# A change to a kernel

A Trainium2 kernel in raw Bass. Each change is traced through the code before it is run; then its result is given, and at the end why.

## The inputs

From the reference program:

~~~python
kernel_name = 'mk_seq_postln_d1_jaxref_r8_73e5c8'
~~~

The reference program's inputs, by name, type and shape:

~~~text
L0_attn_x: float32 [2, 1024, 256]
L0_attn_w_dkv: float32 [256, 64]
L0_attn_w_kr: float32 [256, 64]
L0_attn_w_uk: float32 [64, 2048]
L0_attn_w_uv: float32 [64, 2048]
L0_attn_w_dq: float32 [256, 192]
L0_attn_w_qr: float32 [192, 1024]
L0_attn_w_uq: float32 [192, 2048]
L0_attn_w_o: float32 [2048, 256]
L0_ffn_w1: float32 [682, 256]
L0_ffn_w3: float32 [682, 256]
L0_ffn_w2: float32 [256, 682]
~~~

## The kernel

This version passes the check below. Parts that the changes do not touch are left out, as marked.

~~~python
import math
from contextlib import ExitStack
import numpy as np
import concourse.bass as bass
from concourse import mybir
B, S, D = 2, 1024, 256
H, DR, DN, DV = 16, 64, 128, 128
KVR, QR = 64, 192
HID = 682
THETA = 10000.0
EPS = 1e-5
P = 128
QT = S // P
KT = S // P
KC = D // P
PAIRS = H // 2
HALF = S // 2
GROUPS = 4
HT = -(-HID // P)
LAST = HID - (HT - 1) * P
W = 3 * HT * D
PROB_UP = 2.0 ** 14
VAL_UP = 2.0 ** 8
TILES = 4 * 4
EXP0, PT0, LO0, PV0, OUT0, ROW0, Y0, STORED0 = 2, 4, 2, 1, 1, 1, 2, 1
def rope_tables():
    inv = np.float32(1.0) / np.float32(THETA) ** (np.arange(0, DR, 2, dtype=np.float32) / np.float32(DR))
    ang = np.arange(S, dtype=np.float32)[:, None] * inv[None, :].astype(np.float32)
    cos = np.cos(ang.astype(np.float64)).astype(np.float32).T
    sin = np.sin(ang.astype(np.float64)).astype(np.float32).T
    return np.ascontiguousarray(np.tile(cos, (4, 1))), np.ascontiguousarray(np.tile(sin, (4, 1)))
def build(nc, x, w_dkv, w_kr, w_uk, w_uv, w_dq, w_qr, w_uq, w_o, w1, w3, w2, cos, sin, out):
    F = mybir.dt.float32
    R = mybir.dt.float32r
    F16 = mybir.dt.float16
    I32 = mybir.dt.int32
    ALU = mybir.AluOpType
    ACT = mybir.ActivationFunctionType
    AX = mybir.AxisListType
    SCALE = 1.0 / math.sqrt(DR + DN)
    x_v = x.rearrange("b (t p) d -> b p t d", p=P)
    out_v = out.rearrange("b (t p) d -> b p t d", p=P)
    wo_v = w_o.rearrange("(h n) d -> n h d", n=DV)
    ternary = nc.dram_tensor("ternary", [P, W], F, kind="Internal").ap()
    ctx = ExitStack()
    with ctx:
        def sem(name):
            return ctx.enter_context(nc.semaphore(name))
        def sb(stack, name, shape, dt):
            return stack.enter_context(nc.sbuf_tensor(name, shape, dt))
# ... lines 51 to 53 left out
        def lay(start, *tensors):
            made, at = [], start
            for name, shape, dt in tensors:
                made.append(nc.alloc_sbuf_tensor_at(name, shape, dt, offset=base + at))
                at += -(-math.prod(shape[1:]) * (2 if dt == F16 else 4) // 64) * 64
            top[0] = max(top[0], at)
            return made, at
# ... lines 61 to 75 left out
        def rows_in(slot):
            return QO[:, slot:slot + 3:2, :].rearrange("p s (t d) -> p s t d", d=D)
        xr, res, x1, yo = rows_in(1), rows_in(5), rows_in(9), rows_in(13)
        def tok(rows, t):
            return rows[:, t // 4, t % 4, :]
        (Q_hi, Q_lo, probs), SHARED_AT = lay(
            HEAD_AT, ("Q_hi", [P, 2, S], R), ("Q_lo", [P, 2, S], R), ("probs", [P, 2, S], F))
        (TT,), _ = lay(HEAD_AT, ("TT", [P, W], R))
        (PT_hi, PT_lo), _ = lay(SHARED_AT, ("PT_hi", [P, 2, 2, KT, HALF], F16), ("PT_lo", [P, 2, 2, KT, HALF], F16))
        (xq, xT, tcos, tsin, wkv_raw, wkv, wdq, wdq_b), WORK_AT = lay(
            SHARED_AT, ("xq", [P, QT, D], F), ("xT", [P, KC, S], F), ("tcos", [P, S], F), ("tsin", [P, S], F),
            ("wkv_raw", [P, KC, P], F), ("wkv", [P, KC, P], F), ("wdq", [P, KC, QR], F),
            ("wdq_b", [P, KC, 2, QR - P], F))
# ... lines 89 to 91 left out
        (qmul,), _ = lay(MUL_AT, ("qmul", [P, 4, S], F))
        (Kf, kmul), _ = lay(MUL_AT, ("Kf", [P, S], F), ("kmul", [P, 2, S], F))
        (turned,), _ = lay(SHARED_AT, ("turned", [P, 2, S], F))
        (x1T_hi, x1T_lo, g_hi, g_lo), _ = lay(
            WORK_AT, ("x1T_hi", [P, KC, HALF], R), ("x1T_lo", [P, KC, HALF], R),
            ("g_hi", [P, HT, HALF], R), ("g_lo", [P, HT, HALF], R))
        act = QO[:, 0, :].rearrange("p (t q) -> p t q", t=2)
        gate = QO[:, 2, :].rearrange("p (t q) -> p t q", t=2)
        (wuq_a, wuq_b, wuk, wuv, wo, wqr), AT = lay(
            QO_AT, ("wuq_a", [P, H * DN], F), ("wuq_b", [QR - P, H * DN], F), ("wuk", [KVR, H * DN], F),
            ("wuv", [KVR, H * DV], F), ("wo", [P, H, D], F), ("wqr", [P, 2, H * DR], F))
        (ones, asum), AT = lay(AT, ("ones", [P, P], F), ("asum", [P, 4], F))
        assert AT <= HEAD_AT
        (tern,), AT = lay(HEAD_AT, ("tern", [P, W], R))
        (below,), AT = lay(AT, ("below", [P, HT * D], F))
        assert AT <= SHARED_AT
        (w13, w2n, wT), _ = lay(WORK_AT, ("w13", [P, 2, HT, D], F), ("w2n", [P, KC, HT * P], F), ("wT", [P, 2, 384], F))
        assert top[0] <= 4 * arena.shape[1], (top[0], 4 * arena.shape[1])
        Sa = ctx.enter_context(nc.psum_tensor("Sa", [P, S], F))
        Sb = ctx.enter_context(nc.psum_tensor("Sb", [P, S], F))
        Ta = ctx.enter_context(nc.psum_tensor("Ta", [P, HALF], F))
        Tb = ctx.enter_context(nc.psum_tensor("Tb", [P, HALF], F))
        Oa = ctx.enter_context(nc.psum_tensor("Oa", [P, HALF], F))
        Ob = ctx.enter_context(nc.psum_tensor("Ob", [P, HALF], F))
        SS, TS, OS = (Sa, Sb), (Ta, Tb), (Oa, Ob)
        SQ = (Sa[:, 0:HALF], Sa[:, HALF:S], Sb[:, 0:HALF], Sb[:, HALF:S])
        held = sem("held")
        const_ready = sem("const_ready")
        w_qk_in, w_o_in, w_qr_in, w_ff_in = sem("w_qk_in"), sem("w_o_in"), sem("w_qr_in"), sem("w_ff_in")
        pad_ready = sem("pad_ready")
        wt_ps, wt_sb = sem("wt_ps"), sem("wt_sb")
        prod_ps, prod_hi, prod_lo = sem("prod_ps"), sem("prod_hi"), sem("prod_lo")
        qr_hi, qr_lo = sem("qr_hi"), sem("qr_lo")
        ff_sum, ff_mean, ff_step = sem("ff_sum"), sem("ff_mean"), sem("ff_step")
        ff_tern, ff_ps, ff_sb, ff_out = sem("ff_tern"), sem("ff_ps"), sem("ff_sb"), sem("ff_out")
# ... lines 127 to 148 left out
        def hold(eng, s, value):
            eng.wait_ge(s, value)
            eng.sem_inc(held, 1)
        @block.sync
        def _(sp):
            sp.dma_start(wuq_a[:, :], w_uq[0:P, :]).then_inc(w_qk_in, 16)
            sp.dma_start(wuq_b[:, :], w_uq[P:QR, :]).then_inc(w_qk_in, 16)
            sp.dma_start(wuk[:, :], w_uk).then_inc(w_qk_in, 16)
            sp.dma_start(wuv[:, :], w_uv).then_inc(w_qk_in, 16)
            sp.dma_start(wo[:, :, :], wo_v).then_inc(w_o_in, 16)
            sp.wait_ge(pad_ready, 3)
            for i, w in enumerate((w1, w3)):
                sp.dma_start(w13[:, i, 0:HT - 1, :],
                             w[0:(HT - 1) * P, :].rearrange("(t p) d -> p t d", p=P)).then_inc(w_ff_in, 16)
                sp.dma_start(w13[0:LAST, i, HT - 1, :], w[(HT - 1) * P:HID, :]).then_inc(w_ff_in, 16)
            sp.dma_start(w2n[:, :, 0:HID], w2.rearrange("(t p) h -> p t h", p=P)).then_inc(w_ff_in, 16)
            sp.dma_start(wqr[:, 0, :], w_qr[0:P, :]).then_inc(w_qr_in, 16)
            sp.dma_start(wqr[0:64, 1, :], w_qr[P:QR, :]).then_inc(w_qr_in, 16)
            sp.dma_start(wqr[64:128, 1, :], w_qr[P:QR, :]).then_inc(w_qr_in, 16)
            with sp.Fori(0, B) as b:
                sp.wait_ge(pv_done, b * 2 * PAIRS + PV0)
                sp.dma_start(xq[:, :, :], x_v[b]).then_inc(proj_in, 16)
                for kc in range(KC):
                    sp.dma_start(wkv_raw[:, kc, 0:DR], w_kr[kc * P:(kc + 1) * P, :]).then_inc(proj_in, 16)
                    sp.dma_start(wkv_raw[:, kc, DR:P], w_dkv[kc * P:(kc + 1) * P, :]).then_inc(proj_in, 16)
                    sp.dma_start(wdq[:, kc, :], w_dq[kc * P:(kc + 1) * P, :]).then_inc(proj_in, 16)
                sp.dma_start(tcos[:, :], cos).then_inc(proj_in, 16)
                sp.dma_start(tsin[:, :], sin).then_inc(proj_in, 16)
                for g in range(GROUPS):
                    if g == 1:
                        hold(sp, y_ready, b * 2 + Y0)
                    if g == 3:
                        hold(sp, y_stored, b + STORED0)
                    for j in range(2):
                        sp.wait_ge(rope_sum, b * 2 * GROUPS + 2 * g + j + 1)
                        for s in range(4):
                            sp.dma_start(QO[32 * j:32 * j + 32, 4 * g + s, :],
                                         turned[32 * s:32 * s + 32, j, :]).then_inc(turned_out[j], 16)
                sp.wait_ge(q_split_lo, b * H + 4)
                for h in range(2):
                    sp.dma_start(xr[:, h, :, :], x_v[b][:, 4 * h:4 * h + 4, :]).then_inc(xr_in, 16)
                sp.wait_ge(ff_out, 16)
                sp.wait_ge(pt_ps, b * 2 * TILES * PAIRS + 2 * TILES * PAIRS + PT0)
                sp.dma_start(TT[:, :].bitcast(F), ternary).then_inc(tt_in, 16)
        @block.gpsimd
        def _(pool):
            nc.gpsimd.memset(ident[:, :], 0.0).then_inc(const_ready, 1)
            nc.gpsimd.memset(ones[:, :], 1.0).then_inc(const_ready, 1)
            nc.gpsimd.memset(minus_half[:, :], -0.5).then_inc(const_ready, 1)
            pool.wait_ge(const_ready, 3)
            nc.gpsimd.affine_select(out=ident[:, :], in_=ident[:, :], compare_op=ALU.not_equal, fill=1.0, base=0,
                                    pattern=[[-1, P]], channel_multiplier=1).then_inc(const_ready, 1)
            for i in range(2):
                nc.gpsimd.memset(w13[:, i, HT - 1, :], 0.0).then_inc(pad_ready, 1)
            nc.gpsimd.memset(w2n[:, :, HID:HT * P], 0.0).then_inc(pad_ready, 1)
            pool.sem_inc(y_stored, STORED0)
            with pool.Fori(0, B) as b:
                def split_low(tile, pair, a):
                    pool.wait_ge(q_split_hi, pair * 2 + a + 1)
                    nc.gpsimd.tensor_tensor(Q_lo[:, a, :], QO[:, tile, :], Q_hi[:, a, :].bitcast(F),
                                            ALU.subtract).then_inc(q_split_lo, 1)
                for g in range(GROUPS):
                    for j, op in enumerate((ALU.subtract, ALU.add)):
                        pool.wait_ge(rope_mul, b * 4 * GROUPS + 4 * g + j + 3)
                        if g >= 1:
                            pool.wait_ge(turned_out[j], b * 64 * GROUPS + 64 * g)
                        nc.gpsimd.tensor_tensor(turned[:, j, :], qmul[:, 2 * j, :], qmul[:, 2 * j + 1, :],
                                                op).then_inc(rope_sum, 1)
                    if g == 1:
                        for a in range(2):
                            split_low(a, b * PAIRS, a)
                def widen(group, h):
                    hold(pool, rden_ready, group + 1)
                    src = rden[:, h].rearrange("p a t -> p t a").unsqueeze(3).broadcast_to([P, 4, 2, KVR])
                    nc.gpsimd.tensor_scalar(rden_wide[:, :, :, :], src, 1.0, 1.0, ALU.mult,
                                            ALU.mult).then_inc(wide_ready, 1)
                def pair_pool(p, first, last):
                    pair = b * PAIRS + p
                    if not first:
                        widen(pair * 2 - 1, 1)
                    widen(pair * 2, 0)
                    if not last:
                        for a in range(2):
                            split_low(p * 2 + 2 + a, pair + 1, a)
                pair_pool(0, True, False)
                with pool.Fori(1, PAIRS - 1) as p:
                    pair_pool(p, False, False)
                pair_pool(PAIRS - 1, False, True)
                widen(b * PAIRS * 2 + 2 * PAIRS - 1, 1)
                def power(h, n):
                    pool.wait_ge(ln_step, n)
                    nc.gpsimd.tensor_tensor(rstd[:, 4 * h:4 * h + 4], ve[:, 4 * h:4 * h + 4], minus_half[:, :],
                                            ALU.pow).then_inc(ln_pow, 1)
                for h in range(2):
                    power(h, b * 4 + h + 1)
                for h in range(2):
                    for t in range(HT):
                        pool.wait_ge(ghi_done, b * 2 * HT + HT * h + t + 1)
                        nc.gpsimd.tensor_tensor(g_lo[:, t, :], gate[:, t % 2, :], g_hi[:, t, :].bitcast(F),
                                                ALU.subtract).then_inc(glo_done, 1)
                    power(h, b * 4 + 3 + h)
                    pool.wait_ge(y_ready, b * 2 + h + 1 + Y0)
                    nc.gpsimd.dma_start(out_v[b][:, 4 * h:4 * h + 4, :], yo[:, h, :, :]).then_inc(y_out, 16)
                pool.wait_ge(y_out, b * 32 + 32)
                pool.sem_inc(y_stored, 1)
        @block.scalar
        def _(act_):
            def copy(o, i, scale=1.0):
                return nc.scalar.activation(o, i, ACT.Copy, scale=scale)
            act_.sem_inc(exp_done, EXP0)
            act_.sem_inc(row_ready, ROW0)
            def weights_out(h):
                act_.wait_ge(wt_ps, h + 1)
                if h >= 2:
                    act_.wait_ge(prod_ps, h - 1)
                copy(wT[:, h % 2, :], TS[h % 2][:, 0:384]).then_inc(wt_sb, 1)
            def product_high(j):
                act_.wait_ge(prod_ps, 2 * j + 2)
                tile = 4 * (j // 2) + 2 + j % 2
                copy(Wq_hi[:, tile, :, :], OS[j % 2][:, 0:256].rearrange("p (c m) -> p c m", c=2)).then_inc(prod_hi, 1)
            weights_out(0)
            weights_out(1)
            for h in range(2, H):
                weights_out(h)
                if h % 2 == 0:
                    product_high(h // 2 - 1)
            product_high(PAIRS - 1)
            act_.wait_ge(w_qr_in, 48)
            for j in range(2):
                for c in range(2):
                    src = wqr[:, c, :].rearrange("p (g m two) -> p two g m", two=2, m=P)[:, j]
                    copy(Wq_hi[:, j::4, c, :], src).then_inc(qr_hi, 1)
            for n in range(9):
                act_.wait_ge(ff_ps, n + 1)
                copy(tern[:, n * HALF:(n + 1) * HALF], SQ[n % 4]).then_inc(ff_sb, 1)
            act_.wait_ge(ff_sb, 9)
            act_.dma_start(ternary, tern[:, :].bitcast(F)).then_inc(ff_out, 16)
            with act_.Fori(0, B) as b:
                for n in range(4):
                    act_.wait_ge(xT_ps, b * 4 + n + 1)
                    copy(xT[:, n % 2, n // 2 * HALF:(n // 2 + 1) * HALF], (Ta, Tb, Oa, Ob)[n][:, :]).then_inc(xT_sb, 1)
                act_.wait_ge(kv_ps, b + 1)
                copy(Kf[64:128, :], Sa[64:128, :]).then_inc(k_lat, 1)
                act_.wait_ge(cqa_ps, b + 1)
                copy(cq_hi[:, :], Sb[:, :], SCALE).then_inc(cq_hid, 1)
                act_.wait_ge(cqb_ps, b + 1)
                for n in range(2):
                    copy(cq_s[:, n * HALF:(n + 1) * HALF], TS[n][:, :], SCALE).then_inc(cq_hid, 1)
                act_.wait_ge(k_lat, b + 1)
                act_.wait_ge(k_step, b * 11 + 4)
                copy(K_hi[:, :], Kf[:, :]).then_inc(k_hi, 1)
                act_.wait_ge(v_ps, b + 1)
                copy(V_hi[:, :, :], Oa[:, :].rearrange("p (k c) -> p k c", k=KT)).then_inc(v_hi, 1)
                def split_high(tile, pair, a, free):
                    if free is not None:
                        act_.wait_ge(scores_ready, free)
                    copy(Q_hi[:, a, :], QO[:, tile, :]).then_inc(q_split_hi, 1)
                for g in range(GROUPS):
                    if g == 1:
# ... lines 308 to 310 left out
                    for i in range(2):
                        act_.wait_ge(q_ps, b * 4 * GROUPS + 4 * g + 3 + i)
                        for n in range(2):
                            for a in range(2):
                                bank = (TS, OS)[i][n]
                                copy(QO[64:128, 4 * g + 2 * i + a, n * HALF:(n + 1) * HALF],
                                     bank[64 * a:64 * a + 64, :]).then_inc(lat_out, 1)
                    if g == 1:
                        act_.wait_ge(ff_out, 16)
                        act_.wait_ge(lat_out, b * 8 * GROUPS + 8)
                        for j in range(2):
# ... lines 322 to 324 left out
                def exponent(tile, n):
                    act_.wait_ge(max_ready, tile + 1)
                    act_.wait_ge(pt_ps, tile * 2 + 2)
                    nc.scalar.activation(probs[:, n % 2, :], SS[n % 2][:, :], ACT.Exp, bias=nmax[:, n % 4:n % 4 + 1],
                                         accum_out=den[:, n // 8 % 2, n // 4 % 2, n % 4:n % 4 + 1]).then_inc(exp_done, 1)
                def transposed_high(tile, n):
                    for j in range(2):
                        act_.wait_ge(pt_ps, PT0 + tile * 2 + j + 1)
                        dst = PT_hi[:, n // 8, n // 4 % 2, 4 * j:4 * j + 4, n % 4 * P:n % 4 * P + P]
                        copy(dst, TS[j][:, :].rearrange("p (k q) -> p k q", k=4), PROB_UP).then_inc(pt_hi, 1)
                def row_out(group):
                    act_.wait_ge(row_ps, group + 1)
                    act_.wait_ge(out_ready, group + 1)
                    copy(rden_row[:, :], Ob[:, :]).then_inc(row_ready, 1)
                def pair_act(p, first, last):
                    pair = b * PAIRS + p
                    t0 = pair * TILES
                    for n in range(TILES):
                        if not (last and n == TILES - 1):
                            exponent(t0 + n + 1, n + 1)
                        transposed_high(t0 + n, n)
                        if n in (3, 11) and not (first and n == 3):
                            row_out(pair * 2 + (n // 8) - 1)
                        if n in (10, 14) and not last:
                            split_high(p * 2 + 2 + n // 12, pair + 1, n // 12, t0 + (12 if n == 10 else 16))
# ... lines 350 to 358 left out
                def x1_high(h):
                    act_.wait_ge(x1T_ps, b * 2 + h + 1)
                    for c in range(KC):
                        copy(x1T_hi[:, c, :], TS[c][:, :]).then_inc(x1T_hid, 1)
                for h in range(2):
                    x1_high(h)
                    for t in range(HT):
# ... lines 366 to 369 left out
                        bank = (Oa[:, :], Sa[:, 0:HALF])[t % 2]
                        nc.scalar.activation(act[:, t % 2, :], bank, ACT.Silu, scale=ffs[:, 0:1]).then_inc(silu_done, 1)
                        act_.wait_ge(gate_done, u + 1)
                        if h == 1 and t == 0:
                            act_.wait_ge(y_ps, b * 8 + 4)
                        copy(g_hi[:, t, :], gate[:, t % 2, :]).then_inc(ghi_done, 1)
        @block.vector
        def _(dve):
            dve.sem_inc(pt_lo, LO0)
            dve.sem_inc(out_ready, OUT0)
            dve.sem_inc(y_ready, Y0)
            def product_low(j):
                dve.wait_ge(prod_hi, j + 1)
                tile = 4 * (j // 2) + 2 + j % 2
                bank = OS[j % 2]
                nc.vector.tensor_tensor(Wq_lo[:, tile, :, :], bank[:, 0:256].rearrange("p (c m) -> p c m", c=2),
                                        Wq_hi[:, tile, :, :].bitcast(F), ALU.subtract)
                nc.vector.tensor_copy(Wvo[:, j, :], bank[:, 256:512]).then_inc(prod_lo, 1)
            ff = (w13[:, 0, :, :].rearrange("p t d -> p (t d)"), w13[:, 1, :, :].rearrange("p t d -> p (t d)"),
                  w2n[:, :, :].rearrange("p t h -> p (t h)"))
            def absolute_sums():
                dve.wait_ge(w_ff_in, 80)
                dve.wait_ge(pad_ready, 3)
                for i in range(3):
                    nc.vector.tensor_reduce(asum[:, i:i + 1], ff[i], AX.X, ALU.add,
                                            apply_absolute_value=True).then_inc(ff_sum, 1)
            def ternary_scales():
                dve.wait_ge(ff_mean, 1)
                nc.vector.tensor_scalar(ffs[:, 0:3], Sa[:, 0:3], 1.0 / (HID * D), None, ALU.mult).then_inc(ff_step, 1)
                dve.wait_ge(ff_step, 1)
                nc.vector.tensor_scalar(ffs[:, 3:6], ffs[:, 0:3], 0.5, None, ALU.mult).then_inc(ff_step, 1)
                nc.vector.tensor_tensor(ffs[:, 6:7], ffs[:, 1:2], ffs[:, 2:3], ALU.mult).then_inc(ff_step, 1)
                dve.wait_ge(ff_step, 3)
            def ternary_weight(i):
                if i:
                    dve.wait_ge(ff_tern, i)
                nc.vector.tensor_scalar(below[:, :], ff[i], -1.0, ffs[:, 3 + i:4 + i], ALU.mult, ALU.is_gt).then_inc(ff_step, 1)
                dve.wait_ge(ff_step, 4 + i)
                nc.vector.scalar_tensor_tensor(ff[i], ff[i], ffs[:, 3 + i:4 + i], below[:, :], ALU.is_gt,
                                               ALU.subtract).then_inc(ff_tern, 1)
            for j in range(5):
                product_low(j)
            absolute_sums()
            product_low(5)
            ternary_scales()
            product_low(6)
            ternary_weight(0)
            product_low(7)
            ternary_weight(1)
            ternary_weight(2)
            for j in range(2):
                for c in range(2):
                    dve.wait_ge(qr_hi, 2 * j + c + 1)
                    src = wqr[:, c, :].rearrange("p (g m two) -> p two g m", two=2, m=P)[:, j]
                    nc.vector.tensor_tensor(Wq_lo[:, j::4, c, :], src, Wq_hi[:, j::4, c, :].bitcast(F),
                                            ALU.subtract).then_inc(qr_lo, 1)
            with dve.Fori(0, B) as b:
                dve.wait_ge(proj_in, b * 144 + 144)
# ... lines 428 to 430 left out
                for a in range(2):
                    nc.vector.tensor_copy(wdq_b[:, :, a, :], wdq[:, :, P:QR]).then_inc(w_small, 1)
                K0 = b * 11
                dve.wait_ge(kv_ps, b + 1)
                nc.vector.tensor_tensor(kmul[0:64, 0, :], Sa[0:64, :], tcos[0:64, :], ALU.mult)
                nc.vector.tensor_tensor(kmul[32:64, 1, :], Sa[0:32, :], tsin[0:32, :], ALU.mult).then_inc(k_step, 1)
                nc.vector.tensor_tensor(kmul[0:32, 1, :], Sa[32:64, :], tsin[32:64, :], ALU.mult).then_inc(k_step, 1)
                dve.wait_ge(k_step, K0 + 2)
                nc.vector.tensor_tensor(Kf[0:32, :], kmul[0:32, 0, :], kmul[0:32, 1, :], ALU.subtract).then_inc(k_step, 1)
                nc.vector.tensor_tensor(Kf[32:64, :], kmul[32:64, 0, :], kmul[32:64, 1, :], ALU.add).then_inc(k_step, 1)
                dve.wait_ge(cq_hid, b * 3 + 1)
                nc.vector.scalar_tensor_tensor(cq_lo[:, :], Sb[:, :], SCALE, cq_hi[:, :].bitcast(F), ALU.mult,
                                               ALU.subtract).then_inc(cq_lod, 1)
                dve.wait_ge(cq_hid, b * 3 + 3)
                for n in range(2):
                    low = cq_s[64:128, n * HALF:(n + 1) * HALF]
                    nc.vector.scalar_tensor_tensor(low, TS[n][64:128, :], SCALE, low.bitcast(F), ALU.mult,
                                                   ALU.subtract).then_inc(cq_lod, 1)
                dve.wait_ge(k_lat, b + 1)
                nc.vector.tensor_reduce(vscale[64:128, 0:1], Kf[64:128, :], AX.X, ALU.max,
                                        apply_absolute_value=True).then_inc(k_step, 1)
                dve.wait_ge(k_step, K0 + 5)
                nc.vector.tensor_scalar(vscale[64:128, 1:2], vscale[64:128, 0:1], 1e-30, None, ALU.max).then_inc(k_step, 1)
                dve.wait_ge(k_step, K0 + 6)
                nc.vector.tensor_scalar(vscale[64:128, 0:1].bitcast(I32), vscale[64:128, 1:2].bitcast(I32),
                                        0x7F800000, None, ALU.bitwise_and).then_inc(k_step, 1)
                dve.wait_ge(k_step, K0 + 7)
                nc.vector.reciprocal(vscale[64:128, 2:3], vscale[64:128, 0:1]).then_inc(k_step, 1)
# ... lines 459 to 477 left out
                def maximum(tile, n):
                    dve.wait_ge(scores_ready, tile + 1)
                    nc.vector.tensor_reduce(nmax[:, n % 4:n % 4 + 1], SS[n % 2][:, :], AX.X, ALU.max,
                                            negate=True).then_inc(max_ready, 1)
                def transposed_low(tile, n):
                    for j in range(2):
                        dve.wait_ge(pt_hi, tile * 2 + j + 1)
                        place = (slice(None), n // 8, n // 4 % 2, slice(4 * j, 4 * j + 4), slice(n % 4 * P, n % 4 * P + P))
                        nc.vector.scalar_tensor_tensor(PT_lo[place], TS[j][:, :].rearrange("p (k q) -> p k q", k=4),
                                                       PROB_UP, PT_hi[place], ALU.mult, ALU.subtract).then_inc(pt_lo, 1)
                def reciprocal(group, h):
                    dve.wait_ge(exp_done, EXP0 + group * 8 + 8)
                    nc.vector.reciprocal(rden[:, h], den[:, h]).then_inc(rden_ready, 1)
                def normalise(group, pair_row, h):
                    dve.wait_ge(pv_done, PV0 + group + 1)
                    dve.wait_ge(row_ready, ROW0 + group + 1)
                    nc.vector.scalar_tensor_tensor(QO[:, pair_row, h * HALF:(h + 1) * HALF], Oa[:, :], vscale[:, 3:4],
                                                   rden_row[:, :], ALU.mult, ALU.mult).then_inc(out_ready, 1)
# ... lines 496 to 517 left out
                def statistics(t, n):
                    nc.vector.bn_stats(stats[:, t, :], tok(res, t)).then_inc(att_res, 1)
                    hold(dve, att_res, n + 2)
                    nc.vector.bn_aggr(mv[:, t, :], stats[:, t, :]).then_inc(att_res, 1)
                def add_eps(h, n):
                    dve.wait_ge(att_res, n)
                    nc.vector.tensor_scalar(ve[:, 4 * h:4 * h + 4], mv[:, 4 * h:4 * h + 4, 1], EPS, None,
                                            ALU.add).then_inc(ln_step, 1)
                A0 = b * 48
                def attention_rows(h):
                    for t in range(4 * h, 4 * h + 4):
                        dve.wait_ge(att_ps, b * 8 + t + 1)
                        nc.vector.tensor_tensor(tok(res, t), SQ[t % 4][:, 0:D], tok(xr, t), ALU.add).then_inc(att_res, 1)
                        dve.wait_ge(att_res, A0 + 3 * t + 1)
                        statistics(t, A0 + 3 * t)
                    add_eps(h, A0 + 12 * h + 12)
                def first_norm(h):
                    dve.wait_ge(ln_pow, b * 4 + h + 1)
                    for t in range(4 * h, 4 * h + 4):
                        nc.vector.tensor_scalar(tok(x1, t), tok(res, t), mv[:, t, 0:1], rstd[:, t:t + 1],
                                                ALU.subtract, ALU.mult).then_inc(x1_ready, 1)
# ... lines 539 to 542 left out
                def x1_low(h):
                    for c in range(KC):
                        dve.wait_ge(x1T_hid, b * 4 + 2 * h + c + 1)
                        nc.vector.tensor_tensor(x1T_lo[:, c, :], TS[c][:, :], x1T_hi[:, c, :].bitcast(F),
                                                ALU.subtract).then_inc(x1T_lod, 1)
                def gates(h):
                    for t in range(HT):
                        u = b * 2 * HT + HT * h + t
                        dve.wait_ge(silu_done, u + 1)
                        if HT * h + t >= 2:
                            dve.wait_ge(glo_done, u - 1)
                        bank = (Ob[:, :], Sa[:, HALF:S])[t % 2]
                        nc.vector.tensor_tensor(gate[:, t % 2, :], bank, act[:, t % 2, :], ALU.mult).then_inc(gate_done, 1)
                def results(h):
                    for t in range(4 * h, 4 * h + 4):
                        n = A0 + 24 + 3 * t
                        dve.wait_ge(y_ps, b * 8 + t + 1)
                        nc.vector.scalar_tensor_tensor(tok(res, t), SQ[2 + t % 2][:, 0:D], ffs[:, 6:7],
                                                       tok(x1, t), ALU.mult, ALU.add).then_inc(att_res, 1)
                        dve.wait_ge(att_res, n + 1)
                        statistics(t, n)
# ... lines 564 to 578 left out
        def _(pe):
            mm = nc.tensor.matmul
            pe.sem_inc(pt_ps, PT0)
            pe.sem_inc(pv_done, PV0)
            pe.wait_ge(const_ready, 4)
            pe.wait_ge(w_qk_in, 64)
            def turn_weights(h):
                if h >= 2:
                    pe.wait_ge(wt_sb, h - 1)
                bank, cols = TS[h % 2], slice(h * DN, (h + 1) * DN)
                nc.tensor.transpose(bank[:, 0:128], wuq_a[:, cols], ident[:, :])
                nc.tensor.transpose(bank[:, 128:192], wuq_b[:, cols], ident[0:64, 0:64])
                nc.tensor.transpose(bank[:, 192:256], wuq_b[:, cols], ident[0:64, 0:64])
                nc.tensor.transpose(bank[:, 256:320], wuk[:, cols], ident[0:64, 0:64])
                nc.tensor.transpose(bank[:, 320:384], wuv[:, cols], ident[0:64, 0:64]).then_inc(wt_ps, 1)
            def weight_products(h):
                pe.wait_ge(wt_sb, h + 1)
                j, a = h // 2, h % 2
                if a == 0 and j >= 2:
                    pe.wait_ge(prod_lo, j - 1)
                w, bank = wT[:, a, :], OS[j % 2]
                mm(bank[:, 64 * a:64 * a + 64], w[:, 0:128], w[:, 256:320], start=True, stop=True)
                mm(bank[:, 128 + 64 * a:192 + 64 * a], w[:, 128:256], w[:, 256:320], start=True, stop=True)
                mm(bank[64 * a:64 * a + 64, 256:512], w[:, 320:384], wo[:, h, :], start=True, stop=True).then_inc(prod_ps, 1)
            turn_weights(0)
            turn_weights(1)
            pe.wait_ge(w_o_in, 16)
            for h in range(H):
                weight_products(h)
                if h == 11:
                    pe.wait_ge(ff_sum, 3)
                    mm(Sa[:, 0:3], ones[:, :], asum[:, 0:3], start=True, stop=True).then_inc(ff_mean, 1)
                if h + 2 < H:
                    turn_weights(h + 2)
            for n in range(9):
                pe.wait_ge(ff_tern, n // 3 + 1)
                if n >= 4:
                    pe.wait_ge(ff_sb, n - 3)
                for k in range(4):
                    i = 4 * (n % 3) + k
                    if n < 6:
                        src = w13[:, n // 3, i % HT, i // HT * P:i // HT * P + P]
                    else:
                        src = w2n[:, i % KC, i // KC * P:i // KC * P + P]
                    last = nc.tensor.transpose(SQ[n % 4][:, k * P:(k + 1) * P], src, ident[:, :])
                last.then_inc(ff_ps, 1)
            pe.wait_ge(qr_lo, 4)
            pe.wait_ge(prod_lo, PAIRS)
            pe.wait_ge(ff_sb, 9)
            with pe.Fori(0, B) as b:
                pe.wait_ge(proj_in, b * 144 + 144)
                for n in range(4):
# ... lines 631 to 635 left out
                def project(outs, lhs, signal):
                    for n in range(2):
                        if signal is kv_ps:
                            pe.wait_ge(xT_sb, b * 4 + 2 * n + 2)
                        for kc in range(KC):
                            last = mm(outs[n], lhs(kc), xT[:, kc, n * HALF:(n + 1) * HALF],
                                      start=(kc == 0), stop=(kc == KC - 1))
                    last.then_inc(signal, 1)
                project((Sa[:, 0:HALF], Sa[:, HALF:S]), lambda kc: wkv[:, kc, :], kv_ps)
                pe.wait_ge(y_ready, b * 2 + Y0)
                project((Sb[:, 0:HALF], Sb[:, HALF:S]), lambda kc: wdq[:, kc, 0:P], cqa_ps)
                project((Ta[:, :], Tb[:, :]), lambda kc: wdq_b[:, kc, :, :], cqb_ps)
                def turn_values():
                    hold(pe, k_step, b * 11 + 10)
                    for k in range(KT):
                        last = nc.tensor.transpose(Oa[:, k * KVR:(k + 1) * KVR], kmul[64:128, 0, k * P:(k + 1) * P],
                                                   ident[64:128, 64:128])
                    last.then_inc(v_ps, 1)
                for g in range(GROUPS):
                    for j in range(4):
                        if g == 0 and j == 0:
                            pe.wait_ge(k_lat, b + 1)
# ... lines 658 to 680 left out
                        last.then_inc(q_ps, 1)
                def scores(tile, n, pair):
                    a, q = n // 4 % 2, (n // 8 * 4 + n % 4) * P
                    if n in (0, 4):
                        pe.wait_ge(q_split_lo, pair * 2 + a + 1)
                    pe.wait_ge(exp_done, tile + 1)
                    bank = SS[n % 2]
                    for k, (w, c) in enumerate(((Q_hi, K_hi), (Q_hi, K_lo), (Q_lo, K_hi))):
                        for m in range(2):
                            last = mm(bank[:, m * HALF:(m + 1) * HALF], w[:, a, q:q + P], c[:, m * HALF:(m + 1) * HALF],
                                      start=(k == 0), stop=(k == 2))
                    last.then_inc(scores_ready, 1)
                def transpose_probs(tile, n):
                    pe.wait_ge(exp_done, EXP0 + tile + 1)
                    for j in range(2):
                        pe.wait_ge(pt_lo, tile * 2 + j + 1)
                        for k in range(4):
                            last = nc.tensor.transpose(TS[j][:, k * P:(k + 1) * P],
                                                       probs[:, n % 2, (4 * j + k) * P:(4 * j + k + 1) * P], ident[:, :])
                        last.then_inc(pt_ps, 1)
                def values(group, h, k):
                    if k == 0:
                        pe.wait_ge(pt_lo, LO0 + group * 16 + 16)
                        pe.wait_ge(out_ready, group + 1)
                    for i, (v, pt) in enumerate(((V_hi, PT_hi), (V_lo, PT_hi), (V_hi, PT_lo))):
                        for a in range(2):
                            last = mm(Oa[64 * a:64 * a + 64, :], v[:, k, :], pt[:, h, a, k, :],
                                      start=(k == 0 and i == 0), stop=(k == KT - 1 and i == 2))
                    if k == KT - 1:
                        last.then_inc(pv_done, 1)
                def sums_to_rows(group):
                    pe.wait_ge(wide_ready, group + 1)
                    pe.wait_ge(row_ready, group + 1)
                    for t in range(4):
                        last = nc.tensor.transpose(Ob[:, t * P:(t + 1) * P], rden_wide[:, t], ident[:, :])
                    last.then_inc(row_ps, 1)
                def pair_pe(p, first, last):
                    pair = b * PAIRS + p
                    t0 = pair * TILES
                    for n in range(TILES):
                        if not (last and n >= TILES - 2):
                            scores(t0 + n + 2, (n + 2) % TILES, pair + (n + 2) // TILES)
                        transpose_probs(t0 + n, n)
                        if not (first and n < 8):
                            values(pair * 2 + n // 8 - 1, 1 - n // 8, n % 8)
                            if n % 8 == 2:
                                sums_to_rows(pair * 2 + n // 8 - 1)
# ... lines 728 to 750 left out
                def turn_x1(h):
                    pe.wait_ge(x1_ready, b * 8 + 4 * h + 4)
                    if h:
                        pe.wait_ge(x1T_lod, b * 4 + 2)
                    else:
                        pe.wait_ge(pt_lo, LO0 + b * 2 * TILES * PAIRS + 2 * TILES * PAIRS)
                    for c in range(KC):
                        for t in range(4):
                            last = nc.tensor.transpose(TS[c][:, t * P:(t + 1) * P],
                                                       tok(x1, 4 * h + t)[:, c * P:(c + 1) * P], ident[:, :])
                    last.then_inc(x1T_ps, 1)
# ... lines 762 to 806 left out
_INS = ['L0_attn_x', 'L0_attn_w_dkv', 'L0_attn_w_kr', 'L0_attn_w_uk', 'L0_attn_w_uv', 'L0_attn_w_dq',
        'L0_attn_w_qr', 'L0_attn_w_uq', 'L0_attn_w_o', 'L0_ffn_w1', 'L0_ffn_w3', 'L0_ffn_w2']
def kernel(**inputs):
# ... lines 810 to 815 left out
    for name, a in given:
        a = np.ascontiguousarray(a)
        arrays[name] = a
        args.append(nc.dram_tensor(name, a.shape, mybir.dt.from_np(a.dtype), kind="ExternalInput").ap())
    args.append(nc.dram_tensor("out_dram", (B, S, D), mybir.dt.float32, kind="ExternalOutput").ap())
# ... lines 821 to 824 left out
~~~

## The check

Each version is built for the chip and then run in the instruction-level simulator with its race detector on. The run must end, and the outputs must be finite and agree with the reference within bounds. A version can fail by a data race, a semaphore race, a deadlock, NaN or inf, wrong values, a read of memory that it has not written, or a refusal by the build. The simulator fills memory that was never written with NaN and refuses most reads of bytes that still belong to an earlier tile.

## Change 1, to the kernel above

~~~diff
--- before.py
+++ after.py
@@ -105,7 +105,9 @@
         (tern,), AT = lay(HEAD_AT, ("tern", [P, W], R))
         (below,), AT = lay(AT, ("below", [P, HT * D], F))
         assert AT <= SHARED_AT
-        (w13, w2n, wT), _ = lay(WORK_AT, ("w13", [P, 2, HT, D], F), ("w2n", [P, KC, HT * P], F), ("wT", [P, 2, 384], F))
+        (w13, w2n, wT, AT_sb), _ = lay(
+            WORK_AT, ("w13", [P, 2, HT, D], F), ("w2n", [P, KC, HT * P], F), ("wT", [P, 2, QR + 2 * KVR], F),
+            ("AT", [P, 2, 2, P], F))
         assert top[0] <= 4 * arena.shape[1], (top[0], 4 * arena.shape[1])
         Sa = ctx.enter_context(nc.psum_tensor("Sa", [P, S], F))
         Sb = ctx.enter_context(nc.psum_tensor("Sb", [P, S], F))
@@ -115,12 +117,16 @@
         Ob = ctx.enter_context(nc.psum_tensor("Ob", [P, HALF], F))
         SS, TS, OS = (Sa, Sb), (Ta, Tb), (Oa, Ob)
         SQ = (Sa[:, 0:HALF], Sa[:, HALF:S], Sb[:, 0:HALF], Sb[:, HALF:S])
+        FF = (SQ[2], SQ[3], Ta[:, :], Tb[:, :])
         held = sem("held")
         const_ready = sem("const_ready")
-        w_qk_in, w_o_in, w_qr_in, w_ff_in = sem("w_qk_in"), sem("w_o_in"), sem("w_qr_in"), sem("w_ff_in")
+        w_qk_in = (sem("w_qk_in0"), sem("w_qk_in1"))
+        w_o_in = (sem("w_o_in0"), sem("w_o_in1"), sem("w_o_in2"))
+        w_qr_in, w_ff_in = sem("w_qr_in"), sem("w_ff_in")
         pad_ready = sem("pad_ready")
         wt_ps, wt_sb = sem("wt_ps"), sem("wt_sb")
-        prod_ps, prod_hi, prod_lo = sem("prod_ps"), sem("prod_hi"), sem("prod_lo")
+        prod_ps, at_sb, wvo_sb, back_ps = sem("prod_ps"), sem("at_sb"), sem("wvo_sb"), sem("back_ps")
+        prod_hi, prod_lo = sem("prod_hi"), sem("prod_lo")
         qr_hi, qr_lo = sem("qr_hi"), sem("qr_lo")
         ff_sum, ff_mean, ff_step = sem("ff_sum"), sem("ff_mean"), sem("ff_step")
         ff_tern, ff_ps, ff_sb, ff_out = sem("ff_tern"), sem("ff_ps"), sem("ff_sb"), sem("ff_out")
@@ -151,17 +157,25 @@
             eng.sem_inc(held, 1)
         @block.sync
         def _(sp):
-            sp.dma_start(wuq_a[:, :], w_uq[0:P, :]).then_inc(w_qk_in, 16)
-            sp.dma_start(wuq_b[:, :], w_uq[P:QR, :]).then_inc(w_qk_in, 16)
-            sp.dma_start(wuk[:, :], w_uk).then_inc(w_qk_in, 16)
-            sp.dma_start(wuv[:, :], w_uv).then_inc(w_qk_in, 16)
-            sp.dma_start(wo[:, :, :], wo_v).then_inc(w_o_in, 16)
+            def absorbed_weights(part, heads):
+                cols = slice(heads[0] * DN, heads[1] * DN)
+                sp.dma_start(wuq_a[:, cols], w_uq[0:P, cols]).then_inc(w_qk_in[part], 16)
+                sp.dma_start(wuq_b[:, cols], w_uq[P:QR, cols]).then_inc(w_qk_in[part], 16)
+                sp.dma_start(wuk[:, cols], w_uk[:, cols]).then_inc(w_qk_in[part], 16)
+                sp.dma_start(wuv[:, cols], w_uv[:, cols]).then_inc(w_qk_in[part], 16)
+            def output_weights(part, heads):
+                sp.dma_start(wo[:, heads[0]:heads[1], :], wo_v[:, heads[0]:heads[1], :]).then_inc(w_o_in[part], 16)
+            absorbed_weights(0, (0, 4))
+            output_weights(0, (0, 4))
+            absorbed_weights(1, (4, H))
+            output_weights(1, (4, 8))
             sp.wait_ge(pad_ready, 3)
             for i, w in enumerate((w1, w3)):
                 sp.dma_start(w13[:, i, 0:HT - 1, :],
                              w[0:(HT - 1) * P, :].rearrange("(t p) d -> p t d", p=P)).then_inc(w_ff_in, 16)
                 sp.dma_start(w13[0:LAST, i, HT - 1, :], w[(HT - 1) * P:HID, :]).then_inc(w_ff_in, 16)
             sp.dma_start(w2n[:, :, 0:HID], w2.rearrange("(t p) h -> p t h", p=P)).then_inc(w_ff_in, 16)
+            output_weights(2, (8, H))
             sp.dma_start(wqr[:, 0, :], w_qr[0:P, :]).then_inc(w_qr_in, 16)
             sp.dma_start(wqr[0:64, 1, :], w_qr[P:QR, :]).then_inc(w_qr_in, 16)
             sp.dma_start(wqr[64:128, 1, :], w_qr[P:QR, :]).then_inc(w_qr_in, 16)
@@ -261,28 +275,50 @@
                 act_.wait_ge(wt_ps, h + 1)
                 if h >= 2:
                     act_.wait_ge(prod_ps, h - 1)
-                copy(wT[:, h % 2, :], TS[h % 2][:, 0:384]).then_inc(wt_sb, 1)
+                copy(wT[:, h % 2, :], TS[h % 2][:, 0:QR + 2 * KVR]).then_inc(wt_sb, 1)
+            def products_out(j):
+                act_.wait_ge(prod_ps, 2 * j + 2)
+                if j >= 2:
+                    act_.wait_ge(back_ps, j - 1)
+                bank = OS[j % 2]
+                copy(AT_sb[:, j % 2, 0, :], bank[:, 0:P])
+                copy(AT_sb[:, j % 2, 1, :].rearrange("p (c r) -> p c r", c=2),
+                     bank[:, P:QR].unsqueeze(1).broadcast_to([P, 2, QR - P])).then_inc(at_sb, 1)
             def product_high(j):
-                act_.wait_ge(prod_ps, 2 * j + 2)
+                act_.wait_ge(back_ps, j + 1)
                 tile = 4 * (j // 2) + 2 + j % 2
-                copy(Wq_hi[:, tile, :, :], OS[j % 2][:, 0:256].rearrange("p (c m) -> p c m", c=2)).then_inc(prod_hi, 1)
+                copy(Wq_hi[:, tile, :, :], SQ[j % 2][:, 0:256].rearrange("p (c m) -> p c m", c=2)).then_inc(prod_hi, 1)
+            ff = (w13[:, 0, :, :].rearrange("p t d -> p (t d)"), w13[:, 1, :, :].rearrange("p t d -> p (t d)"),
+                  w2n[:, :, :].rearrange("p t h -> p (t h)"))
+            def absolute_sum(i):
+                if i == 0:
+                    act_.wait_ge(w_ff_in, 80)
+                    act_.wait_ge(pad_ready, 3)
+                else:
+                    act_.wait_ge(ff_sum, i)
+                nc.scalar.activation(below[:, :], ff[i], ACT.Abs, accum_out=asum[:, i:i + 1]).then_inc(ff_sum, 1)
             weights_out(0)
             weights_out(1)
-            for h in range(2, H):
-                weights_out(h)
-                if h % 2 == 0:
+            for h in range(H):
+                if h % 2:
+                    products_out(h // 2)
+                elif h:
                     product_high(h // 2 - 1)
+                if h in (7, 8, 9):
+                    absolute_sum(h - 7)
+                if h + 2 < H:
+                    weights_out(h + 2)
             product_high(PAIRS - 1)
+            for n in range(9):
+                act_.wait_ge(ff_ps, n + 1)
+                copy(tern[:, n * HALF:(n + 1) * HALF], FF[n % 4]).then_inc(ff_sb, 1)
+            act_.wait_ge(ff_sb, 9)
+            act_.dma_start(ternary, tern[:, :].bitcast(F)).then_inc(ff_out, 16)
             act_.wait_ge(w_qr_in, 48)
             for j in range(2):
                 for c in range(2):
                     src = wqr[:, c, :].rearrange("p (g m two) -> p two g m", two=2, m=P)[:, j]
                     copy(Wq_hi[:, j::4, c, :], src).then_inc(qr_hi, 1)
-            for n in range(9):
-                act_.wait_ge(ff_ps, n + 1)
-                copy(tern[:, n * HALF:(n + 1) * HALF], SQ[n % 4]).then_inc(ff_sb, 1)
-            act_.wait_ge(ff_sb, 9)
-            act_.dma_start(ternary, tern[:, :].bitcast(F)).then_inc(ff_out, 16)
             with act_.Fori(0, B) as b:
                 for n in range(4):
                     act_.wait_ge(xT_ps, b * 4 + n + 1)
@@ -379,23 +415,17 @@
             dve.sem_inc(out_ready, OUT0)
             dve.sem_inc(y_ready, Y0)
             def product_low(j):
+                dve.wait_ge(prod_ps, 2 * j + 2)
+                nc.vector.tensor_copy(Wvo[:, j, :], OS[j % 2][:, 256:512]).then_inc(wvo_sb, 1)
                 dve.wait_ge(prod_hi, j + 1)
                 tile = 4 * (j // 2) + 2 + j % 2
-                bank = OS[j % 2]
-                nc.vector.tensor_tensor(Wq_lo[:, tile, :, :], bank[:, 0:256].rearrange("p (c m) -> p c m", c=2),
-                                        Wq_hi[:, tile, :, :].bitcast(F), ALU.subtract)
-                nc.vector.tensor_copy(Wvo[:, j, :], bank[:, 256:512]).then_inc(prod_lo, 1)
+                nc.vector.tensor_tensor(Wq_lo[:, tile, :, :], SQ[j % 2][:, 0:256].rearrange("p (c m) -> p c m", c=2),
+                                        Wq_hi[:, tile, :, :].bitcast(F), ALU.subtract).then_inc(prod_lo, 1)
             ff = (w13[:, 0, :, :].rearrange("p t d -> p (t d)"), w13[:, 1, :, :].rearrange("p t d -> p (t d)"),
                   w2n[:, :, :].rearrange("p t h -> p (t h)"))
-            def absolute_sums():
-                dve.wait_ge(w_ff_in, 80)
-                dve.wait_ge(pad_ready, 3)
-                for i in range(3):
-                    nc.vector.tensor_reduce(asum[:, i:i + 1], ff[i], AX.X, ALU.add,
-                                            apply_absolute_value=True).then_inc(ff_sum, 1)
             def ternary_scales():
                 dve.wait_ge(ff_mean, 1)
-                nc.vector.tensor_scalar(ffs[:, 0:3], Sa[:, 0:3], 1.0 / (HID * D), None, ALU.mult).then_inc(ff_step, 1)
+                nc.vector.tensor_scalar(ffs[:, 0:3], Sb[:, 0:3], 1.0 / (HID * D), None, ALU.mult).then_inc(ff_step, 1)
                 dve.wait_ge(ff_step, 1)
                 nc.vector.tensor_scalar(ffs[:, 3:6], ffs[:, 0:3], 0.5, None, ALU.mult).then_inc(ff_step, 1)
                 nc.vector.tensor_tensor(ffs[:, 6:7], ffs[:, 1:2], ffs[:, 2:3], ALU.mult).then_inc(ff_step, 1)
@@ -407,16 +437,12 @@
                 dve.wait_ge(ff_step, 4 + i)
                 nc.vector.scalar_tensor_tensor(ff[i], ff[i], ffs[:, 3 + i:4 + i], below[:, :], ALU.is_gt,
                                                ALU.subtract).then_inc(ff_tern, 1)
-            for j in range(5):
+            for j in range(PAIRS):
                 product_low(j)
-            absolute_sums()
-            product_low(5)
-            ternary_scales()
-            product_low(6)
-            ternary_weight(0)
-            product_low(7)
-            ternary_weight(1)
-            ternary_weight(2)
+                if j == 4:
+                    ternary_scales()
+                if j >= 5:
+                    ternary_weight(j - 5)
             for j in range(2):
                 for c in range(2):
                     dve.wait_ge(qr_hi, 2 * j + c + 1)
@@ -581,36 +607,34 @@
             pe.sem_inc(pt_ps, PT0)
             pe.sem_inc(pv_done, PV0)
             pe.wait_ge(const_ready, 4)
-            pe.wait_ge(w_qk_in, 64)
             def turn_weights(h):
+                if h in (0, 4):
+                    pe.wait_ge(w_qk_in[h // 4], 64)
                 if h >= 2:
                     pe.wait_ge(wt_sb, h - 1)
                 bank, cols = TS[h % 2], slice(h * DN, (h + 1) * DN)
                 nc.tensor.transpose(bank[:, 0:128], wuq_a[:, cols], ident[:, :])
                 nc.tensor.transpose(bank[:, 128:192], wuq_b[:, cols], ident[0:64, 0:64])
-                nc.tensor.transpose(bank[:, 192:256], wuq_b[:, cols], ident[0:64, 0:64])
-                nc.tensor.transpose(bank[:, 256:320], wuk[:, cols], ident[0:64, 0:64])
-                nc.tensor.transpose(bank[:, 320:384], wuv[:, cols], ident[0:64, 0:64]).then_inc(wt_ps, 1)
+                nc.tensor.transpose(bank[:, 192:256], wuk[:, cols], ident[0:64, 0:64])
+                nc.tensor.transpose(bank[:, 256:320], wuv[:, cols], ident[0:64, 0:64]).then_inc(wt_ps, 1)
             def weight_products(h):
+                if h in (0, 4, 8):
+                    pe.wait_ge(w_o_in[h // 4], 16)
                 pe.wait_ge(wt_sb, h + 1)
                 j, a = h // 2, h % 2
                 if a == 0 and j >= 2:
+                    pe.wait_ge(at_sb, j - 1)
+                    pe.wait_ge(wvo_sb, j - 1)
+                w, bank = wT[:, a, :], OS[j % 2]
+                mm(bank[64 * a:64 * a + 64, 0:QR], w[:, 192:256], w[:, 0:QR], start=True, stop=True)
+                mm(bank[64 * a:64 * a + 64, 256:512], w[:, 256:320], wo[:, h, :], start=True, stop=True).then_inc(prod_ps, 1)
+            def turn_products(j):
+                pe.wait_ge(at_sb, j + 1)
+                if j >= 2:
                     pe.wait_ge(prod_lo, j - 1)
-                w, bank = wT[:, a, :], OS[j % 2]
-                mm(bank[:, 64 * a:64 * a + 64], w[:, 0:128], w[:, 256:320], start=True, stop=True)
-                mm(bank[:, 128 + 64 * a:192 + 64 * a], w[:, 128:256], w[:, 256:320], start=True, stop=True)
-                mm(bank[64 * a:64 * a + 64, 256:512], w[:, 320:384], wo[:, h, :], start=True, stop=True).then_inc(prod_ps, 1)
-            turn_weights(0)
-            turn_weights(1)
-            pe.wait_ge(w_o_in, 16)
-            for h in range(H):
-                weight_products(h)
-                if h == 11:
-                    pe.wait_ge(ff_sum, 3)
-                    mm(Sa[:, 0:3], ones[:, :], asum[:, 0:3], start=True, stop=True).then_inc(ff_mean, 1)
-                if h + 2 < H:
-                    turn_weights(h + 2)
-            for n in range(9):
+                nc.tensor.transpose(SQ[j % 2][:, 0:P], AT_sb[:, j % 2, 0, :], ident[:, :])
+                nc.tensor.transpose(SQ[j % 2][:, P:2 * P], AT_sb[:, j % 2, 1, :], ident[:, :]).then_inc(back_ps, 1)
+            def turn_ternary(n):
                 pe.wait_ge(ff_tern, n // 3 + 1)
                 if n >= 4:
                     pe.wait_ge(ff_sb, n - 3)
@@ -620,11 +644,26 @@
                         src = w13[:, n // 3, i % HT, i // HT * P:i // HT * P + P]
                     else:
                         src = w2n[:, i % KC, i // KC * P:i // KC * P + P]
-                    last = nc.tensor.transpose(SQ[n % 4][:, k * P:(k + 1) * P], src, ident[:, :])
+                    last = nc.tensor.transpose(FF[n % 4][:, k * P:(k + 1) * P], src, ident[:, :])
                 last.then_inc(ff_ps, 1)
-            pe.wait_ge(qr_lo, 4)
-            pe.wait_ge(prod_lo, PAIRS)
-            pe.wait_ge(ff_sb, 9)
+            turn_weights(0)
+            turn_weights(1)
+            for h in range(H):
+                weight_products(h)
+                if h == 9:
+                    pe.wait_ge(ff_sum, 3)
+                    mm(Sb[:, 0:3], ones[:, :], asum[:, 0:3], start=True, stop=True).then_inc(ff_mean, 1)
+                if h % 2 == 0 and h:
+                    turn_products(h // 2 - 1)
+                if h + 2 < H:
+                    turn_weights(h + 2)
+                if h == 14:
+                    for n in range(2):
+                        turn_ternary(n)
+            turn_products(PAIRS - 1)
+            for n in range(2, 9):
+                turn_ternary(n)
+            pe.wait_ge(ff_sb, 8)
             with pe.Fori(0, B) as b:
                 pe.wait_ge(proj_in, b * 144 + 144)
                 for n in range(4):
@@ -642,6 +681,7 @@
                                       start=(kc == 0), stop=(kc == KC - 1))
                     last.then_inc(signal, 1)
                 project((Sa[:, 0:HALF], Sa[:, HALF:S]), lambda kc: wkv[:, kc, :], kv_ps)
+                pe.wait_ge(ff_sb, 9)
                 pe.wait_ge(y_ready, b * 2 + Y0)
                 project((Sb[:, 0:HALF], Sb[:, HALF:S]), lambda kc: wdq[:, kc, 0:P], cqa_ps)
                 project((Ta[:, :], Tb[:, :]), lambda kc: wdq_b[:, kc, :, :], cqb_ps)
@@ -651,6 +691,8 @@
                         last = nc.tensor.transpose(Oa[:, k * KVR:(k + 1) * KVR], kmul[64:128, 0, k * P:(k + 1) * P],
                                                    ident[64:128, 64:128])
                     last.then_inc(v_ps, 1)
+                pe.wait_ge(qr_lo, 4)
+                pe.wait_ge(prod_lo, PAIRS)
                 for g in range(GROUPS):
                     for j in range(4):
                         if g == 0 and j == 0:
~~~

### Trace

1. The hunks, in order:
- Layout: `wT` shrinks to `[P, 2, 320]` and `AT_sb` `[P, 2, 2, P]` is new, both at WORK_AT.
- Names: `FF = (SQ[2], SQ[3], Ta, Tb)`; `w_qk_in` splits in two and `w_o_in` in three; `at_sb`, `wvo_sb`, `back_ps` are new.
- SP: weight loads are cut by head columns, and wo heads 8-15 move behind w2n.
- ACT: `products_out` is new, `product_high` reads Sa banks, `absolute_sum` comes from DVE, and the ternary copies now precede the wqr copies.
- DVE: `product_low` copies Wvo first; the mean is read from Sb; the order becomes one loop.
- PE: products come out as [kvr, qr] and are turned back by `turn_products`; ternary turns interleave; waits before the batch loop move inside it.

2. Space. At WORK_AT: w13 12288 + w2n 6144 + wT 2560 + AT 2048 = 23040 bytes. The x1T/g layout at the same start takes 4096+4096+12288+12288 = 32768, so `top[0]` is not raised. `below` ends at 18432+6144 = 24576, equal to Q_hi+Q_lo+probs.

3. Values. Is the new product the same matrix? `mm(bank[64 * a:64 * a + 64, 0:QR], w[:, 192:256], w[:, 0:QR])` gives wuk·wuqᵀ, that is [kvr, qr], on partitions 64a. `AT_sb[...,0,:]` takes qr 0..127; slot 1 takes qr 128..191 twice by a zero-step source. Transposing gives partition qr, column 64a+kvr, and for c=1 the 64 rows duplicated. The old code gave the same, through wuq_b turned twice. Wvo uses columns 256:320, where wuv is now turned. N=192 and N=256 fit one bank. Every product is one start=True matmul, so clearing the bank's bits loses no partial sum.

4. Loads. `turn_weights` waits `w_qk_in[0]` at h=0 and `[1]` at h=4, each 64 from four DMAs covering heads 0-3 and 4-15. `w_o_in[h // 4]` at 0, 4, 8 covers 0-3, 4-7, 8-15. Every wait asks for the full total of its semaphore.

5. Slots. `weights_out(h)` waits `prod_ps >= h-1`, so product h-2 has read wT. `products_out(j)` waits `back_ps >= j-1`, so turn j-2 has read AT_sb. PE at even h waits `at_sb` and `wvo_sb` >= j-1, so both readers of OS are through. `turn_products(j)` waits `prod_lo >= j-1`, so Sa bank j%2 is free. The first of the two copies in `products_out` has no increment; the Trainium skill's queue notes give ScalarE a strict FIFO, and the second copy carries `at_sb`.

6. Can the start stall? ACT copies wT 0 and 1; PE does product 0 and turn 2 (wt_sb 1); ACT weights_out(2) needs wt_ps 3, prod_ps 1. ACT h=1 needs prod_ps 2, which PE h=1 gives. PE h=2 runs turn_products(0) on at_sb 1, then ACT h=2 takes back_ps 1. The start moves.

7. Middle: PE h=9 waits `ff_sum` 3. ACT h=7 gives products_out(3), sum 0, weights_out(9); h=8 needs back_ps 4, from turn_products(3) in PE h=8, whose own needs are at_sb 4 and prod_lo 2; h=9 needs prod_ps 10, issued before the PE wait. Sum 2 follows and `ff_mean` rises. DVE takes it after product_low(4).

8. End: PE h=14 waits ff_tern 1. ternary_weight(0) follows product_low(5), which needs prod_hi 6, ACT h=12, back_ps 6, PE h=12. All precede. turn_products(7) needs at_sb 8 and prod_lo 6. product_low(7) needs prod_hi 8, after back_ps 8. Then ff_tern 3 rises and n=6..8 run. n=4 needs ff_sb 1, which ACT supplies after product_high(7). No cycle.

9. `below` and `asum`. ACT writes `below` three times, each waiting on `ff_sum`. DVE first writes it after ff_mean, which follows ff_sum 3. Padding and weights are awaited by `w_ff_in` 80 and `pad_ready` 3. Abs is one of the filler functions of every set by the Trainium skill's ScalarE page, and accum_out is an ordinary form.

10. Moved waits: may the batch loop overwrite OS while DVE still copies Wvo(6) or Wvo(7)? The old `prod_lo, PAIRS` stood before the loop. Now turn_ternary(6) waits ff_tern 3, and ternary_weight(2) runs in DVE order after product_low(7). So Oa, Ob and Sa are free at loop entry. `ff_sb` 8 covers n=4..7, hence Ta, Tb and Sb's second bank; n=8 sits in FF[0], Sb's first bank, guarded by `ff_sb, 9` before the Sb projection. turn_ternary(2) into Ta comes after wt_sb 16.

11. Moved wqr. It lies in the QO range, whose rows are written first by latent copies after q_ps and by SP after rope_sum. PE waits `qr_lo` 4 and `prod_lo` 8 before the q products; rope_sum follows DVE work placed after the wqr reads. Wq_hi and Wq_lo are complete by then. ACT's wqr copies need only ff_sb 9 and DMAs, while PE is by then past its turns, so no loop arises. Lines hidden between 631 and 635 do not enter this.

12. w13, w2n, wT and AT_sb under the loop's buffers: writes by DVE and ACT come after kv_ps or cqa_ps, which PE raises after its last read. The hidden layout of lines 89-91 is not needed for that.

13. Bank sharing. `products_out(j)` on ACT reads OS[j%2][:, 0:192] after prod_ps 2j+2, and `product_low(j)` on DVE reads OS[j%2][:, 256:512] after the same value. Nothing orders these two; the old code put DVE behind prod_hi. The Trainium skill's PSUM page says that ScalarE read with VectorE read on one bank × quadrant raises PSUM_COLLISION on silicon. They are both reads, of disjoint columns, so no byte depends on their order; a memory race needs a write. The PE write that follows waits for both. Whether the simulator's detector counts two reads as a bank conflict is not settled by the printed lines. This stays the one open risk.

14. Other bank pairs: while PE writes SQ[(j+1)%2], ACT and DVE read SQ[j%2], and DVE follows ACT through prod_hi. The mean in Sb is read before ff_tern 1, which guards turn_ternary(0). These close.

15. Weighing. Values, counts, slots and moved waits hold on every schedule traced. The riskiest new access is the paired read of OS in step 13; as to data, `pe.wait_ge(at_sb, j - 1)` with `pe.wait_ge(wvo_sb, j - 1)` closes it against the next write. The forecast is a pass, with a bank conflict reported between the two reads as the main alternative.

Verdict before the run: it passes the check (chance of passing: 75 in 100).

### Result

The version failed with a data race.

~~~text
PsumBankConflict: PSUM bank conflict (core 0): Activation READ(Oa) and the earlier DVE READ(Oa) both use PSUM bank 6, partitions 0-31, and nothing orders them: the earlier instruction is DVE instruction #1 and engine Activation is only synchronized with DVE instructions through #0.
Prior Instruction I-1760 : DVE TensorCopy wait:S[prod_ps]>=2 out=[dt.float32@Wvo_52_set:[[2048, 128], [1, 256]]] in=[dt.float32@Oa_set+256:[[512, 128], [1, 256]]]  update:S[wvo_sb]++1
Current Instruction I-512 : ACT Activation wait:S[prod_ps]>=2 out=[dt.float32@AT_108_set:[[512, 128], [1, 128]]] in=[dt.float32@Oa_set:[[512, 128], [1, 128]], 0, 1, 0] func=ActivationFunctionType.Copy 
~~~

## Trying a fix

Step 13 names this fault as its open risk: at j = 0, DVE's `Wvo` TensorCopy (I-1760) and ACT's `AT_sb` copy (I-512) both wait only `prod_ps` >= 2 and read `Oa`, bank 6. A repair can order the engines; `at_sb` already marks ACT's last read.

~~~diff
--- before.py
+++ after.py
@@ -416,5 +416,5 @@
             dve.sem_inc(y_ready, Y0)
             def product_low(j):
-                dve.wait_ge(prod_ps, 2 * j + 2)
+                dve.wait_ge(at_sb, j + 1)
                 nc.vector.tensor_copy(Wvo[:, j, :], OS[j % 2][:, 256:512]).then_inc(wvo_sb, 1)
                 dve.wait_ge(prod_hi, j + 1)
~~~

`at_sb` >= j + 1 puts DVE's read behind both ACT copies and, through ACT's own wait, behind `prod_ps` 2j + 2. No loop arises: `products_out(j)` needs `wvo_sb` only up to j - 1 and `prod_lo` up to j - 3, and `prod_hi` j + 1 was due later anyway. The next PE write still waits for both readers. The remaining risk is a second fault hidden behind the first, in the moved waits or left-out layout lines. Chance of passing: 86 in 100.

The patched version passed the check.

The run confirms the order that `at_sb` gives and the end of the check's fault; the patched version was not run on a chip. The patch cures it and gives up the two engines' overlap on one OS bank. The forecast's "`prod_lo` up to j - 3" is false: `turn_products(j - 1)` precedes product 2j + 1 on PE and waits for j - 2; at j = 7 `ff_tern` 1 needs `prod_lo` 6. Still no loop.

## Why change 1 failed

The rule is about bank and quadrant: the PSUM page that step 13 cites counts ScalarE reads against VectorE reads, disjoint columns included. Before the change, DVE's wait for `prod_hi`, which the ACT copy of that bank raised, kept the reads apart.

A chip would be harmed when the reads overlap: the page reports PSUM_COLLISION on 20 of 20 executes, mostly with wrong data. This kernel on a chip: not run.

The trace in hindsight. Step 13 found the exact pair and then weighed it wrongly. It wrote "a memory race needs a write" and left the detector's view of two reads open, although the PSUM page it cited includes reads against reads. Its "no byte depends on their order" is false on a chip, where colliding reads mostly return wrong data. The `wvo_sb` and `at_sb` waits on PE order the next write against each reader, not the two readers against each other. The equal waits `act_.wait_ge(prod_ps, 2 * j + 2)` and `dve.wait_ge(prod_ps, 2 * j + 2)` showed it before the run. Step 15 rested on PE's waits and kept the pass.

Step 5 closed the slots for buffer reuse only, a narrower question than bank sharing. The patched version also bears out steps 6 to 8: the run ends, so the order of waits that they trace does not stall. Step 9's "each waiting on `ff_sum`" is false for the first write of `below`, which waits for `w_ff_in` and `pad_ready`; that has no part in this fault.

To carry over. When a change adds or moves an access to PSUM, or the wait in front of one, check that it is ordered against every other engine's access to that bank and quadrant, reads of disjoint columns included.
